# A change to a kernel

A Trainium2 kernel in raw Bass. Each change is traced through the code before it is run; then its result is given, and at the end why.

## The inputs

The reference program's inputs, by name, type and shape:

~~~text
L0_attn_x: float32 [2, 1024, 128]
L0_attn_wq: float32 [128, 128]
L0_attn_bq: float32 [128]
L0_attn_wk: float32 [128, 128]
L0_attn_bk: float32 [128]
L0_attn_wv: float32 [128, 128]
L0_attn_bv: float32 [128]
L0_attn_wo: float32 [128, 128]
L0_attn_bo: float32 [128]
L0_ffn_w1_w: float32 [512, 128]
L0_ffn_w1_s: float32 [512]
L0_ffn_w2_w: float32 [512, 128]
L0_ffn_w2_s: float32 [512]
L0_ffn_h1_w: float32 [512, 512]
L0_ffn_h1_s: float32 [512]
L0_ffn_h2_w: float32 [512, 512]
L0_ffn_h2_s: float32 [512]
L0_ffn_w3_w: float32 [128, 512]
L0_ffn_w3_s: float32 [128]
~~~

## The kernel

This version passes the check below. Parts that the changes do not touch are left out, as marked.

~~~python
from contextlib import ExitStack
import concourse.bass as bass
from concourse import mybir
ALU = mybir.AluOpType
ACT = mybir.ActivationFunctionType
AX = mybir.AxisListType
F32 = mybir.dt.float32
F32R = mybir.dt.float32r
BF16 = mybir.dt.bfloat16
P = 128
B, L, D = 2, 1024, 128
H, DH = 16, 8
HID = 512
TOK = B * L
SCALE = 1.0 / H ** 0.5
EPS = 1e-5
C = 512
NC_ = TOK // C
HG = 4
NG = H // HG
G_ALL = B * NG
QC = L // C
ARENA = 16512
SLOT_BYTES = 16384
LATE_AT = ARENA + 6 * SLOT_BYTES + TOK * 4 + 3 * D * 4
U_ALL = G_ALL * QC
KT = L // P
PARTS = 3
HALVES = 2
ROWS = DH * HALVES * HALVES
GROUP = 64
MROWS = GROUP
TROWS = MROWS - PARTS
PAIR = HG // 2
QT = C // P
TURNS = HG * QT
LEAD = 14
RUN = 3
AHEAD = 2 * (TURNS + LEAD)
WHOLE = TURNS + LEAD - RUN
RUN_BEFORE = 2
FOLD = 3
FOLD_BANKS = (6, 1)
PER = 4
STEPS = PER * KT
ITERS = U_ALL // PER
LOAD_INC = [16 * 8, 16 * 4]
STORE_INC = 16 * HALVES
MROW_INC = 32
MT = HID // P
TILES = C // P
FIRST_BANKS, LATE_BANKS = [7, 0, 6, 1], (4, 5)
MAX_BANK = 2
JOB_BANKS = [0, 1, 6, 7]
STEPS_ALL = U_ALL * KT
SCORES = U_ALL * KT * HG
RUN_COLS = C * RUN // HG
RUNS = (2 * U_ALL * TURNS - AHEAD + RUN - 1) // RUN
TAIL = (RUN * (RUNS + RUN_BEFORE)) // HG
GROUPS_ALL = RUNS + STEPS_ALL - (TAIL - 1)
TURN_AT = {min((2 * TURNS * (w + 1) - 1 - AHEAD) // RUN + 3, RUNS): w for w in range(1, U_ALL)}
def heads(n):
    return ((1, 0, 3, 2), (1, 3, 0, 2))[n // HG >= TAIL][n % HG]
def scores_of(g):
    if g < RUNS:
        return range(RUN * (g + RUN_BEFORE), min(RUN * (g + RUN_BEFORE + 1), TAIL * HG))
    k = g - RUNS + TAIL - 1
    return range((k + 1) * HG, min((k + 2) * HG, SCORES))
def turn_halves(g):
    return range(AHEAD + RUN * g, min(AHEAD + RUN * (g + 1), 2 * U_ALL * TURNS)) if g < RUNS else range(0)
def pieces_of(g):
    if g < 0:
        return []
    if g >= RUNS:
        k = g - RUNS + TAIL - 1
        return [(k, 0, C)]
    c0, c1 = RUN_COLS * g, RUN_COLS * (g + 1) if g < RUNS - 1 else (TAIL - 1) * C
    return [(k, max(c0 - k * C, 0), min(c1 - k * C, C)) for k in range(c0 // C, (c1 - 1) // C + 1)]
def unit_from(g):
    return next((k // KT for k, c0, _ in pieces_of(g) if c0 == 0 and k % KT == 0), None)
def unit_to(g):
    return next((k // KT for k, _, c1 in pieces_of(g) if c1 == C and k % KT == KT - 1), None)
def bank_plan():
    order, last, plan = FIRST_BANKS[:-1], {}, {}
    held = FIRST_BANKS[-1]
    def place(key):
        bank = order.pop(0)
        order.append(bank)
        plan[key] = bank, last.get(bank)
        last[bank] = key
    place(("max", 0))
    for g in range(-RUN_BEFORE, GROUPS_ALL):
        if g in TURN_AT and g < RUNS:
            place(("max", TURN_AT[g]))
        for n in scores_of(g):
            if n == TAIL * HG:
                order[:0] = LATE_BANKS
                last.update({bank: ("reduced", 2 * U_ALL * TURNS) for bank in LATE_BANKS})
            place(("score", n))
        if g in TURN_AT and g >= RUNS:
            place(("max", TURN_AT[g]))
        w = unit_from(g)
        if w == 0:
            plan["pv", w] = held, None
        elif w is not None:
            place(("pv", w))
            order.remove(plan["pv", w][0])
            order.insert(0 if g >= RUNS else len(order), held)
            last[held] = ("unit", w - 1)
            held = plan["pv", w][0]
    return plan
PLAN = bank_plan()
WO_BANK, X1T_BANK, INEXACT_BANK = [2, 3, 6, 7], [2, 3, 6, 7], 2
GATE_BANKS, GELU_BANK = [(0, 2, 6), (0, 2, 4)], 4
W3_BANK, BACK_BANK = [6, 6, 0, 6, 2], [7, 7, 1, 7, 3]
SLICE = {"w1": 0, "w2": 1, "h1": 2, "h2": 2 + MT, "w3": 2 + 2 * MT}
SLICES = 3 + 2 * MT
LATE = SLICES + TOK // P * D // HID
PIECE = LATE // (ITERS - 1)
FLAGGED, FOLDS = 8, 7
W_STEPS = range(0, 2 * SLICES, 2)
W_RUNS = [RUNS - 26 + 5 * n // 2 for n in range(SLICES)]
STAGES = [(name, 2 * b + c) for b in range(B) for name in ("gate", "h1", "h2") for c in range(2)]
SLOT = dict(zip(STAGES, (0, 1, 2, 3, 0, 1, 2, 3, 0, 1, 2, 3)))
GELUS = [s for s in STAGES if s[0] != "gate"]
RING = 4
MOVES = [(0, 0, 8), (1, 0, 6), (1, 6, 7), (1, 7, 8)]
MOVED = [16 * HG * ((u1 - u0 + QC - 1) // QC) for _, u0, u1 in MOVES]
PIECES = [(0, 0, 4), (1, 0, 4), (2, 0, 4), (3, 0, 2), (3, 2, 4)]
JOBS = [("k", 0), ("k", 1), ("q", 0), ("q", 1), ("k", 2), ("k", 3), ("q", 2), ("q", 3)]
EARLY = 4
WARM, FILL = 9, 2
def gate_bank(c, m):
    return GATE_BANKS[c // QC][(c % QC * MT + m) % 3]
def head_of(t):
    return 2 * (t % 2) + t % TURNS // (2 * QT), t % TURNS // 2 % QT
def fold_bank(t):
    return MAX_BANK + (t + WHOLE) % 4
def build(nc, xT, wqT, wkT, wvT, woT, bq, bk, bv, bo, late,
          w1s, w2s, h1s, h2s, w3s, k_dram, q_dram, d_dram, den_dram, out):
    with ExitStack() as ctx:
        def sb(name, shape, dt=F32):
            return ctx.enter_context(nc.sbuf_tensor(name, shape, dt))
        def sem(name):
            return ctx.enter_context(nc.semaphore(name))
        arena = [sb(f"arena{n}", [P, PARTS * MT * TOK], BF16) for n in range(2)]
        xT_sb = sb("xT_sb", [P, TOK])
        wq_sb, wk_sb, wv_sb = (sb(f"w{n}_sb", [P, D]) for n in "qkv")
        wo_sb = wq_sb
        late_sb = sb("late_sb", [P, LATE, HID])
        w_sb = late_sb[:, 0:SLICES, :]
        xres = late_sb[:, SLICES:LATE, :].rearrange("p n (a d) -> p (n a) d", d=D)
        w_high = sb("w_high", [P, SLICES, HID])
        kd = w_high[:, 0:PAIR, :].bitcast(F32R)
        kd_part = [w_high[:, PAIR + j, :] for j in range(HALVES)]
        w_low = nc.alloc_sbuf_tensor_at("w_low", [P, SLICES, HID], F32, offset=LATE_AT)
        bq_sb, bk_sb = sb("bq_sb", [P, 1]), sb("bk_sb", [P, 1])
        bv_bc, bo_bc = (sb(n, [P, D]) for n in ("bv_bc", "bo_bc"))
        s3_sb = sb("s3_sb", [P, 1])
        s_sb = {n: sb(f"{n}_sb", [P, MT]) for n in ("w1s", "w2s", "h1s", "h2s")}
        ident, ident_bf = sb("ident", [P, P]), sb("ident_bf", [P, P], BF16)
        hid = [nc.alloc_sbuf_tensor_at(f"hid{n}", [P, HALVES, MT, C], F32, offset=at)
               for n, at in enumerate((ARENA, ARENA + SLOT_BYTES, ARENA + 2 * SLOT_BYTES, ARENA + 5 * SLOT_BYTES))]
        qx = nc.alloc_sbuf_tensor_at("qx", [P, 2, QC, PAIR, C], F32R, offset=ARENA)
        kx = nc.alloc_sbuf_tensor_at("kx", [P, 2, PAIR, L], F32R, offset=ARENA + 2 * QC * PAIR * C * 4)
        low = arena[0][:, 8 * PAIR * L:].bitcast(F32).rearrange("p (n t) -> p n t", n=2)
        attn = arena[1][:, 0:2 * U_ALL * C].bitcast(F32).rearrange("p (u c) -> p u c", c=C)
        wk_neg = attn[:, 2, 0:D]
        def over_sb(t):
            return attn[:, U_ALL - 4 + t % 4, :]
        probs_2 = arena[1][:, 2 * U_ALL * C:].bitcast(F32).rearrange("p (s h c) -> p s h c", s=2, h=HG)
        prt = sb("prt", [P, 4 * TOK], BF16)
        high = prt[:, 0:4 * TOK].bitcast(F32).rearrange("p (n t) -> p n t", n=2)
        part = {n: (high[:, a], low[:, a]) for a, n in enumerate("qk")}
        proj = late_sb[:, 0:4, :]
        den = prt[:, 0:2 * TOK].bitcast(F32)
        x1T = prt[:, 2 * TOK:4 * TOK].bitcast(F32).rearrange("p (s j t) -> p s j t", s=2, j=HALVES)
        attn_c = xT_sb
        den_c = [sb(f"den_c{n}", [P, (u1 - u0) * C * HG // P]) for n, (_, u0, u1) in enumerate(MOVES)]
        v_sb = sb("v_sb", [P, G_ALL, KT, HG * DH])
        v_pad = sb("v_pad", [P, 2, KT, HG, 32])
        gate, zT = (v_pad[:, :, :, :, :].rearrange("p s k h e -> p (s k h e)")[:, n * 2 * C:(n + 1) * 2 * C]
                    .rearrange("p (s c) -> p s c", s=2) for n in range(2))
        negmax = sb("negmax", [P, 2, 2, TURNS])
        negmin = sb("negmin", [P, 2, TURNS])
        zeros = sb("zeros", [P, TURNS])
# ... lines 187 to 191 left out
        def probs(k):
            if k >= TAIL:
                return probs_2[:, (k - TAIL) % 2]
            return hf if k % 3 == 2 else probs_2[:, k % 3]
        nonzero = hf[:, :, :].rearrange("p n c -> p (n c)").bitcast(BF16)\
            .rearrange("p (n c) -> p n c", c=HID)
        ones = sb("ones", [P, 1], BF16)
        inexact = sb("inexact", [1, 1], mybir.dt.int32)
        z = sb("z", [P, 2, TILES, D])
        any_more = sb("any_more", [1, 1])
        warmed = sb("warmed", [P, 1])
        stats, mv = sb("stats", [P, TILES, 6]), sb("mv", [P, 2, TILES, 2])
        veps, rstd, power = sb("veps", [P, 2, TILES]), sb("rstd", [P, 2, TILES]), sb("power", [P, TILES])
        ps = ctx.enter_context(nc.psum_tensor("ps", [P, 8, C], F32))
        def turned(w):
            return ps[:, PLAN["max", w][0], :].bitcast(BF16)[:, 0:P]
        in_x = [sem(f"in_x{c}") for c in range(NC_)]
        in_k, in_q, in_v = sem("in_k"), sem("in_q"), sem("in_v")
# ... lines 210 to 247 left out
        exp_done = sem("exp_done")
        pv_done = sem("pv_done")
        unit_out = sem("unit_out")
        moved = [sem(f"moved{n}") for n in range(len(MOVES))]
# ... lines 252 to 261 left out
        inexact_set = sem("inexact_set")
        chunk_normed = sem("chunk_normed")
        wo_done = sem("wo_done")
        z_ready = sem("z_ready")
        stats_ready = sem("stats_ready")
        var_ready = sem("var_ready")
        pow_step = sem("pow_step")
        rstd_ready = sem("rstd_ready")
        x1_ready = sem("x1_ready")
        x1_turned = sem("x1_turned")
        x1_split = sem("x1_split")
        tile_mm = sem("tile_mm")
        silu_done = sem("silu_done")
# ... lines 275 to 285 left out
        def half(t):
            return t.bitcast(F32R)
        def tile_before(stage, m):
            n = STAGES.index(stage)
            if n == 0:
                return []
            name, c = STAGES[n - 1]
            if name == "gate":
                return [(gate_ready, c * MT + m + 1)]
            return [(gelu_ready, GELUS.index((name, c)) * MT + m + 1)]
        block = ctx.enter_context(nc.Block())
        @block.sync
        def _(sp):
# ... lines 299 to 307 left out
            def store_k(b, j, g0, g1, done):
                rows = slice(g0 * HG * DH, g1 * HG * DH)
                sp.dma_start(k_dram[b * NG + g0:b * NG + g1, :, :, j].rearrange("g h d t -> (g h d) t"),
                             part["k"][j][rows, b * L:(b + 1) * L]).then_inc(done, 16)
            def store_q(c, i, g0, g1, done):
                b, qc = c // QC, c % QC
                rows = slice(g0 * HG * DH, g1 * HG * DH)
                sp.dma_start(q_dram[i, qc, b * NG + g0:b * NG + g1].rearrange("g h d j t -> (g h d) j t"),
                             part["q"][i][rows, c * C:(c + 1) * C].unsqueeze(1)
                             .broadcast_to([(g1 - g0) * HG * DH, HALVES, C])).then_inc(done, 16)
            def load_k(g, slot, t0, t1, done):
                for r in range(2):
                    for i in range(HALVES):
                        at = r * GROUP + i * HALVES * DH
                        src = k_dram[bass.ds(g, 1), r * PAIR:(r + 1) * PAIR].rearrange("o h d j t -> (o d j) h t")
                        sp.dma_start(kx[at:at + HALVES * DH, slot, :, t0:t1].bitcast(F32), src[:, :, t0:t1])\
                          .then_inc(done, 16)
            def load_q(g, slot, qc):
                for r in range(2):
                    for i in range(HALVES):
                        at = r * GROUP + i * HALVES * DH
                        src = q_dram[i, qc, bass.ds(g, 1), r * PAIR:(r + 1) * PAIR]\
                            .rearrange("o h d j t -> (o d j) h t")
                        sp.dma_start(qx[at:at + HALVES * DH, slot, qc].bitcast(F32), src)\
                          .then_inc(rows_in[slot][qc], 16)
            def load_max(i, w):
                slot, qc = w // QC % 2, w % QC
                sp.wait_ge(max_copied, i * PER + w + 1)
                for r in range(2):
                    sp.dma_start(qx[r * GROUP + TROWS:r * GROUP + MROWS, slot, qc].bitcast(F32)
                                 .rearrange("i h t -> i (h t)"),
                                 mT[PARTS * TURNS // 2 * r:PARTS * TURNS // 2 * (r + 1), w % 2, :])\
                      .then_inc(mrow_in[w % 2], 16)
# ... lines 341 to 392 left out
            with sp.Fori(0, ITERS - 1) as i:
# ... lines 394 to 396 left out
                for slot in range(2):
                    base, g = i * (STEPS * HG) + slot * 2 * KT * HG, i * 2 + slot + 2
                    sp.wait_ge(scores, base + KT * HG)
                    load_q(g, slot, 0)
# ... lines 401 to 408 left out
            def gather(n):
                b, u0, u1 = MOVES[n]
                sp.wait_ge(unit_out, b * 8 + u1 + 1)
                for j in range(HG):
                    row = attn[32 * j + DH:32 * j + DH + 1, b * 8 + u0:b * 8 + u1, :]
                    sp.dma_start(den_c[n][32 * j:32 * j + 32, :],
                                 row.rearrange("o u c -> o (u c)").rearrange("o (x y) -> o x y", x=32))\
                      .then_inc(den_in[n], 16)
            def spread(n):
                b, u0, u1 = MOVES[n]
                sp.wait_ge(den_ready, n + 1)
                g0, g1 = u0 // QC, (u1 + QC - 1) // QC
                t0, t1 = (0, L) if u1 - u0 >= QC else (u0 % QC * C, u0 % QC * C + C)
                dram = den_dram[b, :, g0:g1, t0:t1]
                sp.dma_start(dram, den_c[n][:, :]).then_inc(den_out, 16)
                sp.wait_ge(den_out, 16 * n + 16)
                for g in range(g0, g1):
                    sp.dma_start(den[g * HG * DH:(g + 1) * HG * DH, b * L + t0:b * L + t1],
                                 dram[:, g - g0].unsqueeze(1).broadcast_to([HG, DH, t1 - t0]))\
                      .then_inc(den_back[n], 16)
            def move(n):
                b, u0, u1 = MOVES[n]
                sp.wait_ge(unit_out, b * 8 + u1 + 1)
                for g in range(u0 // QC, (u1 + QC - 1) // QC):
                    q0, q1 = max(u0, g * QC), min(u1, g * QC + QC)
                    for j in range(HG):
                        sp.dma_start(attn_c[(g * HG + j) * DH:(g * HG + j + 1) * DH,
                                            b * L + (q0 - g * QC) * C:b * L + (q1 - g * QC) * C],
                                     attn[32 * j:32 * j + DH, b * 8 + q0:b * 8 + q1, :]
                                     .rearrange("d u c -> d (u c)")).then_inc(moved[n], 16)
# ... lines 439 to 453 left out
            out_t = out.rearrange("(t p) d -> p t d", p=P)
            def store(n, c, t0, t1):
                sp.wait_ge(out_ready, n + 1)
                at = bass.ds(c * TILES + t0, t1 - t0)
                sp.dma_start(out_t[:, at, :], xres[:, at, :]).then_inc(out_in, 16)
            for n, (c, t0, t1) in enumerate(PIECES):
                store(n, c, t0, t1)
            sp.wait_ge(out_in, 16 * len(PIECES))
        @block.scalar
        def _(act):
            act.dma_start(wk_sb[:], wkT).then_inc(in_k, 16)
            act.dma_start(wq_sb[:], wqT).then_inc(in_q, 16)
            def warm(func):
                nc.scalar.activation(warmed[:], zeros[:, 0:1], func)
            act.wait_ge(zeros_set, 1)
            nc.scalar.activation(warmed[:], zeros[:, 0:1], ACT.Exp).then_inc(unit_out, 1)
            def bias(name):
                return (bq_sb if name == "q" else bk_sb)[:, 0:1]
            def store_q_first(i):
                act.dma_start(q_dram[i, 0, 0:1].rearrange("g h d j t -> (g h d) j t"),
                              part["q"][i][0:HG * DH, 0:C].unsqueeze(1).broadcast_to([HG * DH, HALVES, C]))\
                   .then_inc(q_first, 16)
# ... lines 476 to 505 left out
            def exp(n):
                act.wait_ge(scores, n + 1)
                nc.scalar.activation(probs(n // HG)[:, heads(n), :], ps[:, PLAN["score", n][0], :], ACT.Exp,
                                     scale=SCALE).then_inc(exp_done, 1)
            attn_flat = arena[1][:, 0:2 * U_ALL * C].bitcast(F32)
            def copy_max(w):
                act.wait_ge(max_turned, w + 1)
                nc.scalar.activation(mT[:, w % 2, :], turned(w), ACT.Copy).then_inc(max_copied, 1)
            def copy_unit(w):
                act.wait_ge(pv_done, (w + 1) * KT)
                nc.scalar.activation(attn_flat[:, w * C:(w + 1) * C], ps[:, PLAN["pv", w][0], :], ACT.Copy)\
                   .then_inc(unit_out, 1)
            def copy_over(t):
                act.wait_ge(max_scores, 2 * t + 3 - (t - FOLD) % 2)
                if t >= FOLD + 4:
                    act.wait_ge(max_taken, 2 * (t - 3))
                nc.scalar.activation(over_sb(t), ps[:, FOLD_BANKS[t % 2], :], ACT.Relu).then_inc(over, 1)
# ... lines 523 to 526 left out
            for g in range(-RUN_BEFORE, GROUPS_ALL):
                if g in TURN_AT and g < RUNS:
                    copy_max(TURN_AT[g])
                if g > RUNS and unit_to(g - 1) is not None:
                    late_unit = unit_to(g - 1)
                else:
                    late_unit = None
                for n in scores_of(g):
                    exp(n)
                    if g >= RUNS and n % HG == 1:
                        if late_unit is not None:
                            copy_unit(late_unit)
                        if g in TURN_AT:
                            copy_max(TURN_AT[g])
                if g < RUNS and unit_to(g) is not None:
                    copy_unit(unit_to(g))
                if g in W_RUNS:
# ... lines 544 to 549 left out
            def silu(c, m):
                n = c * MT + m
                act.wait_ge(tile_mm, STAGES.index(("gate", c)) * MT + m + 1)
                if n >= 2:
                    act.wait_ge(gated, n - 1)
                nc.scalar.activation(gate[:, m % 2, :], ps[:, gate_bank(c, m), :], ACT.Silu,
                                     scale=s_sb["w1s"][:, m:m + 1]).then_inc(silu_done, 1)
            def round_gate(c, m):
                act.wait_ge(gated, c * MT + m + 1)
                nc.scalar.activation(half(hid[SLOT["gate", c]][:, 0, m, :]), hf[:, m % RING, :],
                                     ACT.Copy).then_inc(gate_high, 1)
            def gelu(name, c, m):
                act.wait_ge(tile_mm, STAGES.index((name, c)) * MT + m + 1)
                for done, count in tile_before((name, c), m):
                    act.wait_ge(done, count)
                bank, scale = ps[:, GELU_BANK + m % 2, :], s_sb[name + "s"][:, m:m + 1]
                nc.scalar.activation(hf[:, m % RING, :], bank, ACT.Gelu, scale=scale).then_inc(gelu_done, 1)
                nc.scalar.activation(half(hid[SLOT[name, c]][:, 0, m, :]), bank, ACT.Gelu, scale=scale)\
                  .then_inc(gelu_done, 1)
            def scale_out(n):
                c, t0, t1 = PIECES[n]
                act.wait_ge(w3_done, n + 1)
                if n >= 2:
                    act.wait_ge(w3_back, n - 1)
                nc.scalar.activation(zT[:, n % 2, 0:(t1 - t0) * P], ps[:, W3_BANK[n], 0:(t1 - t0) * P], ACT.Identity,
                                     scale=s3_sb[:, 0:1]).then_inc(w3_scaled, 1)
            def gate_chunk(c):
                for m in range(MT):
                    silu(c, m)
                    if (c, m) in ((1, MT - 1), (3, MT - 1)):
                        warm(ACT.Gelu)
                    if m % 2 == 1:
                        round_gate(c, m - 1)
            def gelu_chunk(name, c):
                for m in range(MT):
                    gelu(name, c, m)
# ... lines 586 to 605 left out
        def _(pool):
# ... lines 607 to 628 left out
            def stage_v(g, slot):
                nc.gpsimd.tensor_copy(
                    v_pad[:, slot, :, :, 0:DH],
                    v_sb[:, :, :, :].rearrange("p g k (h d) -> p (g k) h d", h=HG)[:, bass.ds(g * KT, KT), :, :]
                ).then_inc(v_staged, 1)
# ... lines 634 to 662 left out
            def left_w(n):
                pool.wait_ge(w_rounded, n + 1)
                nc.gpsimd.tensor_tensor(half(w_low[:, n, :]), w_sb[:, n, :], w_high[:, n, :],
                                        ALU.subtract).then_inc(w_left, 1)
            with pool.Fori(0, ITERS - 1) as i:
                split_max(i, 1)
                split_max(i, 2)
                pool.wait_ge(pv_done, i * STEPS + STEPS // 2)
                stage_v(i * 2 + 2, 0)
                split_max(i, 3)
                split_max(i, 4)
                pool.wait_ge(pv_done, i * STEPS + STEPS)
                stage_v(i * 2 + 3, 1)
            def rstds(n, slot, k):
                pool.wait_ge(var_ready, n + 1)
                nc.gpsimd.tensor_scalar(veps[:, slot, 0:k], mv[:, slot, 0:k, 1], EPS, None, ALU.add)\
                  .then_inc(pow_step, 1)
                pool.wait_ge(pow_step, n + 1)
                nc.gpsimd.tensor_tensor(rstd[:, slot, 0:k], veps[:, slot, 0:k], power[:, 0:k], ALU.pow)\
                  .then_inc(rstd_ready, 1)
            def left_gate(c):
                dst = hid[SLOT["gate", c]]
                for m in range(MT):
                    pool.wait_ge((gate_high, gate_high_odd)[m % 2], (c * MT + m) // 2 + 1)
                    if m % 2 == 1:
                        pool.wait_ge(gated, c * MT + m + 1)
                    nc.gpsimd.tensor_tensor(half(dst[:, 1, m, :]), hf[:, m % RING, :], dst[:, 0, m, :],
                                            ALU.subtract).then_inc(gate_ready, 1)
            for k in range(STEPS):
                if k % KT == 3 and k // KT + 1 < PER:
                    split_max(ITERS - 1, k // KT + 1)
                if k in W_STEPS:
# ... lines 695 to 700 left out
            for c in (0, 1):
                rstds(c, c % 2, TILES)
            left_gate(0)
            left_gate(1)
            rstds(2, 0, TILES)
            rstds(3, 1, TILES)
            left_gate(2)
            left_gate(3)
            rstds(NC_, 0, TILES)
            for n in range(1, len(PIECES)):
                c, t0, t1 = PIECES[n]
                rstds(n + NC_, n % 2, t1 - t0)
        @block.vector
        def _(dve):
            def split(n):
                name, c = JOBS[n]
                at = slice(c * C, (c + 1) * C)
                dve.wait_ge(split_high, n + 1)
                nc.vector.scalar_tensor_tensor(
                    out=part[name][1][:, at].bitcast(F32R), in0=ps[:, JOB_BANKS[n % 4], :],
                    scalar=(bq_sb if name == "q" else bk_sb)[:, 0:1], in1=part[name][0][:, at],
                    op0=ALU.add, op1=ALU.subtract).then_inc(split_low, 1)
            def no_rows(slot):
                for r in range(2):
                    at = slice(r * GROUP + ROWS, (r + 1) * GROUP)
                    nc.vector.memset(qx[at, slot].bitcast(F32), 0.0).then_inc(rows_set, 1)
# ... lines 727 to 736 left out
            for c in range(NC_):
                dve.wait_ge(v_proj, c + 1)
                b, k0 = c // (NC_ // B), (c % (NC_ // B)) * TILES
                nc.vector.tensor_tensor(
                    v_sb[:, b * NG:(b + 1) * NG, k0:k0 + TILES, :],
                    ps[:, MAX_BANK + c, :].rearrange("p (t g e) -> p g t e", t=TILES, g=NG),
                    bv_bc[:, :].rearrange("p (g e) -> p g e", g=NG).unsqueeze(2)
                    .broadcast_to([P, NG, TILES, HG * DH]),
                    ALU.add).then_inc(v_ready, 1)
            def turn(t):
                dve.wait_ge(max_scores, 2 * t + 2)
                bank = MAX_BANK + 2 * (t % 2)
                h, q = head_of(t)
                nc.vector.tensor_reduce(negmax[:, t // TURNS % 2, 0, h * QT + q:h * QT + q + 1],
                                        ps[:, bank:bank + 2, :], AX.XY, ALU.max, negate=True)\
                  .then_inc(max_taken, 2)
            def turn_folded(t):
                dve.wait_ge(over, t - FOLD + 1)
                h, q = head_of(t)
                nc.vector.tensor_tensor_reduce(over_sb(t), ps[:, fold_bank(t), :], over_sb(t),
                                               -1.0, 3.0e38, ALU.add, ALU.min,
                                               negmax[:, t // TURNS % 2, 0, h * QT + q:h * QT + q + 1])\
                  .then_inc(max_taken, 2)
            def turn_half(i, m):
                dve.wait_ge(max_scores, i * (2 * PER * TURNS) + m + 1)
                t = m // 2
                h, q = head_of(t % (PER * TURNS) + PER * TURNS)
                nc.vector.tensor_reduce(negmax[:, t // TURNS % 2, m % 2, h * QT + q:h * QT + q + 1],
                                        ps[:, MAX_BANK + m % 4, :], AX.X, ALU.max, negate=True)\
                  .then_inc(max_taken, 1)
            def larger(i, w):
                dve.wait_ge(max_taken, i * (2 * PER * TURNS) + (w + 1) * 2 * TURNS)
                if w > 0:
                    dve.wait_ge(max_split, i * PER + w)
                nc.vector.tensor_tensor(negmin[:, w % 2, :], negmax[:, w % 2, 0, :], negmax[:, w % 2, 1, :],
                                        ALU.min).then_inc(max_ready, 1)
# ... lines 773 to 781 left out
            def turn_halves_from(i, m0, m1):
                for m in range(m0, m1):
                    turn_half(i, m)
                    if m % (2 * TURNS) == 0:
                        larger(i, m // (2 * TURNS) - 1)
            with dve.Fori(0, ITERS - 1) as i:
                turn_halves_from(i, 2 * WHOLE, 2 * WHOLE + 2 * PER * TURNS)
            def invert(n):
                dve.wait_ge(den_in[n], 64)
                nc.vector.reciprocal(den_c[n][:], den_c[n][:]).then_inc(den_ready, 1)
            def norm(c):
                if c == 0:
                    dve.wait_ge(den_back[0], 16 * NG)
                    dve.wait_ge(moved[0], MOVED[0])
                if c == QC:
                    dve.wait_ge(den_back[1], 16 * (NG - 1))
                    dve.wait_ge(moved[1], MOVED[1])
                if c >= QC:
                    dve.wait_ge(den_back[c], 16)
                    dve.wait_ge(moved[c], MOVED[c])
                at = slice(c * C, (c + 1) * C)
                nc.vector.tensor_tensor(attn_c[:, at], attn_c[:, at], den[:, at], ALU.mult)\
                  .then_inc(chunk_normed, 1)
            def flag(n0, n1, at, done):
                dve.wait_ge(w_left, n1)
                nc.vector.tensor_scalar(nonzero[:, at:at + n1 - n0, :], w_low[:, n0:n1, :], 0.0, None,
                                        ALU.not_equal).then_inc(flagged, 1)
                dve.wait_ge(flagged, done)
            def fold(n, done):
                nc.vector.tensor_tensor(nonzero[:, 0:n, :], nonzero[:, 0:n, :], nonzero[:, n:2 * n, :],
                                        ALU.add).then_inc(flagged, 1)
                dve.wait_ge(flagged, done)
            def statistics(n, slot, psum, add):
                tiles = add.shape[1]
                zc = z[:, slot, 0:tiles]
                nc.vector.tensor_tensor(zc, psum.rearrange("p (t d) -> p t d", t=tiles), add, ALU.add)\
                  .then_inc(z_ready, 1)
                dve.wait_ge(z_ready, n + 1)
                for t in range(tiles):
                    ins = nc.vector.bn_stats(stats[:, t, :], zc[:, t, :])
                ins.then_inc(stats_ready, 1)
                dve.wait_ge(stats_ready, n + 1)
                for t in range(tiles):
                    ins = nc.vector.bn_aggr(mv[:, slot, t, :], stats[:, t, :])
                ins.then_inc(var_ready, 1)
            def normalize(n, slot, dst):
                dve.wait_ge(rstd_ready, n + 1)
                for t in range(dst.shape[1]):
                    ins = nc.vector.tensor_scalar(dst[:, t, :], z[:, slot, t, :], mv[:, slot, t, 0:1],
                                                  rstd[:, slot, t:t + 1], ALU.subtract, ALU.mult)
                return ins
            def first_stats(c):
                dve.wait_ge(wo_done, c + 1)
                if c == 0:
                    dve.wait_ge(xres_ready, 1)
                statistics(c, c % 2, ps[:, WO_BANK[c], :], xres[:, c * TILES:(c + 1) * TILES, :])
            def first_apply(c):
                if c == 0:
                    dve.wait_ge(v_staged, G_ALL)
                normalize(c, c % 2, x1[:, c * TILES:(c + 1) * TILES, :]).then_inc(x1_ready, 1)
            def split_x1(c):
                bank = ps[:, X1T_BANK[c], :]
                dve.wait_ge(x1_turned, c + 1)
                if c >= 2:
                    dve.wait_ge(tile_mm, (STAGES.index(("gate", c - 2)) + 1) * MT)
                nc.vector.tensor_copy(half(x1T[:, c % 2, 0, :]), bank).then_inc(x1_split, 1)
                dve.wait_ge(x1_split, 2 * c + 1)
                nc.vector.tensor_tensor(half(x1T[:, c % 2, 1, :]), bank, x1T[:, c % 2, 0, :], ALU.subtract)\
                  .then_inc(x1_split, 1)
            def gate_tile_out(out, c, m):
                return nc.vector.scalar_tensor_tensor(
                    out=out, in0=ps[:, gate_bank(c, m) + 1, :], scalar=s_sb["w2s"][:, m:m + 1],
                    in1=gate[:, m % 2, :], op0=ALU.mult, op1=ALU.mult)
            def gate_tile(c, m):
                n = c * MT + m
                dve.wait_ge(silu_done, n + 1)
                for done, count in tile_before(("gate", c), m):
                    dve.wait_ge(done, count)
                if m % 2 == 1:
                    gate_tile_out(half(hid[SLOT["gate", c]][:, 0, m, :]), c, m).then_inc(gate_high_odd, 1)
                gate_tile_out(hf[:, m % RING, :], c, m).then_inc(gated, 1)
            def left_gelu(name, c, m):
                n, dst = GELUS.index((name, c)) * MT + m, hid[SLOT[name, c]]
                dve.wait_ge(gelu_done, 2 * n + 2)
                nc.vector.tensor_tensor(half(dst[:, 1, m, :]), hf[:, m % RING, :], dst[:, 0, m, :],
                                        ALU.subtract).then_inc(gelu_ready, 1)
            turn_halves_from(ITERS - 1, 2 * WHOLE, 2 * WHOLE + 4 * KT)
            invert(0)
            turn_halves_from(ITERS - 1, 2 * WHOLE + 4 * KT, 2 * PER * TURNS)
            larger(ITERS - 1, PER - 1)
            dve.wait_ge(max_split, U_ALL)
            norm(0)
            norm(1)
            first_stats(0)
            first_stats(1)
            invert(1)
            first_apply(0)
            first_apply(1)
            flag(0, FLAGGED, 0, 1)
            fold(4, 2)
            split_x1(0)
            split_x1(1)
            fold(2, 3)
            fold(1, 4)
            flag(FLAGGED, SLICES, 1, 5)
            fold(2, 6)
            fold(1, 7)
            dve.wait_ge(counted, 1)
            nc.vector.tensor_reduce(any_more[:], ps[0:1, INEXACT_BANK, :], AX.X, ALU.max)\
              .then_inc(flagged, 1)
            dve.wait_ge(flagged, FOLDS + 1)
            nc.vector.tensor_scalar(inexact[:], any_more[:], 0.0, None, ALU.is_gt).then_inc(inexact_set, 1)
            invert(2)
            dve.wait_ge(in_ffn, 80)
            for m in range(MT):
                gate_tile(0, m)
            invert(3)
            gate_tile(1, 0)
            gate_tile(1, 1)
            gate_tile(1, 2)
            gate_tile(1, 3)
            norm(2)
            for m in range(MT):
                left_gelu("h1", 0, m)
                if m == 2:
                    first_stats(2)
            norm(3)
            first_apply(2)
            for m in range(MT):
                left_gelu("h1", 1, m)
                if m == 2:
                    first_stats(3)
            first_apply(3)
            for m in range(MT):
                left_gelu("h2", 0, m)
                if m == 0:
                    split_x1(2)
            for m in range(MT):
                left_gelu("h2", 1, m)
                if m == 0:
                    split_x1(3)
            def last_stats(n):
                c, t0, t1 = PIECES[n]
                dve.wait_ge(w3_back, n + 1)
                statistics(n + NC_, n % 2, ps[:, BACK_BANK[n], 0:(t1 - t0) * P],
                           x1[:, c * TILES + t0:c * TILES + t1, :])
            def last_apply(n):
                c, t0, t1 = PIECES[n]
                normalize(n + NC_, n % 2, xres[:, c * TILES + t0:c * TILES + t1, :]).then_inc(out_ready, 1)
            for c in (2, 3):
                for m in range(MT):
                    gate_tile(c, m)
            last_stats(0)
            for m in range(MT):
                left_gelu("h1", 2, m)
                if m == 2:
                    last_stats(1)
            last_apply(0)
            for stage in (("h1", 3), ("h2", 2), ("h2", 3)):
                for m in range(MT):
                    if (stage, m) == (("h1", 3), 1):
                        last_apply(1)
                    if (stage, m) == (("h2", 3), 2):
                        last_stats(2)
                    left_gelu(*stage, m)
            last_apply(2)
            last_stats(3)
            dve.wait_ge(out_ready, 3)
            last_stats(4)
            last_apply(3)
            last_apply(4)
        @block.tensor
        def _(pe):
            def busy(n, bank, cols=C):
                for _ in range(n):
                    nc.tensor.matmul(ps[:, bank, 0:cols], nonzero[:, 0, 0:P], nonzero[:, 0, 0:cols],
                                     start=True, stop=True)
            def job(n):
                name, c = JOBS[n]
                pe.wait_ge(in_x[c], 16)
                if n == EARLY:
                    pe.wait_ge(apart_low, 1)
                if n >= EARLY:
                    pe.wait_ge(split_low, n - EARLY + 1)
                nc.tensor.matmul(ps[:, JOB_BANKS[n % 4], :], (wq_sb if name == "q" else wk_sb)[:],
                                 xT_sb[:, c * C:(c + 1) * C], start=True, stop=True).then_inc(job_done, 1)
# ... lines 968 to 981 left out
            for c in range(NC_):
                pe.wait_ge(in_x[c], 16)
                for t in range(TILES):
                    ins = nc.tensor.matmul(ps[:, MAX_BANK + c, t * P:(t + 1) * P],
                                           xT_sb[:, c * C + t * P:c * C + (t + 1) * P], wv_sb[:],
                                           start=True, stop=True)
                ins.then_inc(v_proj, 1)
            for n in range(EARLY, len(JOBS)):
                job(n)
            pe.wait_ge(proj_ready, 1)
            busy(FILL, FIRST_BANKS[1])
            def turn_half(m):
# ... lines 994 to 998 left out
                elif m >= 4:
                    pe.wait_ge(max_taken, m - 3)
                if part == 1 and t % (QC * TURNS) == 0 and t >= PER * TURNS:
                    pe.wait_ge(rows_late[slot], t // (PER * TURNS) * LOAD_INC[1])
                if part == 0:
# ... lines 1004 to 1009 left out
            def rows_of(t):
                slot, qc, (h, q) = t // (QC * TURNS) % 2, t // TURNS % QC, head_of(t)
                at, h = slice(h // PAIR * GROUP, h // PAIR * GROUP + TROWS), h % PAIR
                return at, h, qx[at, slot, qc, h, q * P:(q + 1) * P]
            def fold_first(t):
                at, h, rows = rows_of(t)
                pe.wait_ge(max_taken, 2 * (t - 3) if t >= FOLD + 4 else 2 * (FOLD - (fold_bank(t) - MAX_BANK) // 2))
                if t % TURNS == 0:
                    pe.wait_ge(rows_in[0][t // TURNS % QC], LOAD_INC[t // TURNS % QC])
                nc.tensor.matmul(ps[:, fold_bank(t), :], rows, kx[at, 0, h, 0:C], start=True, stop=True)\
                  .then_inc(max_scores, 1)
            def fold_apart(t):
                at, h, rows = rows_of(t)
                if t >= FOLD + 2:
                    pe.wait_ge(over, t - 1 - FOLD)
                nc.tensor.matmul(ps[:, FOLD_BANKS[t % 2], :], rows, kd[at, h, :], start=True, stop=True)\
                  .then_inc(max_scores, 1)
            def bank_free(prior):
                if prior is None:
                    return
                kind, n = prior
                if kind == "max":
                    pe.wait_ge(max_copied, n + 1)
                elif kind == "score":
                    pe.wait_ge(exp_done, n + 1)
                elif kind == "unit":
                    pe.wait_ge(unit_out, n + 2)
                else:
                    pe.wait_ge(max_taken, n)
            def turn_max(w):
                pe.wait_ge(max_split, w + 1)
                bank_free(PLAN["max", w][1])
                nc.tensor.transpose(turned(w), mpart[:, w % 2, :], ident_bf[:])\
                  .then_inc(max_turned, 1)
            def score(n):
                w, kt, h = n // (KT * HG), n // HG % KT, heads(n)
                slot, qc = w // QC % 2, w % QC
                bank, prior = PLAN["score", n]
                bank_free(prior)
                if n % (KT * HG) == 0:
                    pe.wait_ge(mrow_in[w % 2], (w // 2 + 1) * MROW_INC)
                at = slice(h // PAIR * GROUP, h // PAIR * GROUP + MROWS)
                nc.tensor.matmul(ps[:, bank, :], kx[at, slot, h % PAIR, kt * P:(kt + 1) * P],
                                 qx[at, slot, qc, h % PAIR, :], start=True, stop=True)\
                  .then_inc(scores, 1)
            def product(k, c0, c1):
                w, kt = k // KT, k % KT
                if c0 == 0:
                    if kt == 0 and w % QC == 0:
                        pe.wait_ge(v_staged, w // QC + 1)
                    pe.wait_ge(exp_done, k * HG + HG)
                    if kt == 0:
                        bank_free(PLAN["pv", w][1])
                for n in range(HG):
                    ins = nc.tensor.matmul(ps[32 * n:32 * n + 32, PLAN["pv", w][0], c0:c1],
                                           v_pad[:, w // QC % 2, kt, n, :], probs(k)[:, n, c0:c1],
                                           start=(kt == 0 and c0 == 0), stop=(kt == KT - 1 and c1 == C),
                                           tile_position=(0, 32 * n))
                if c1 == C:
                    ins.then_inc(pv_done, 1)
            pe.wait_ge(v_ready, NC_)
            pe.wait_ge(rows_set, 2)
            pe.wait_ge(ones_set, 3)
            for t in range(FOLD):
                turn_half(2 * t)
                turn_half(2 * t + 1)
                busy(1, FIRST_BANKS[1])
                busy(1, FIRST_BANKS[1], C // 2)
            pe.wait_ge(kd_set, 2)
            pe.wait_ge(kd_in, LOAD_INC[1])
            pe.wait_ge(proj_ready, EARLY)
            for t in range(FOLD, WHOLE, 2):
                fold_first(t)
                fold_first(t + 1)
                fold_apart(t)
                fold_apart(t + 1)
                busy(1, FIRST_BANKS[1])
                busy(1, FIRST_BANKS[1], C // 2)
                if t == TURNS + 3:
                    pe.wait_ge(ident_ready, 3)
                    turn_max(0)
            pe.wait_ge(rows_set, 4)
            pe.wait_ge(ones_set, 5)
            pe.wait_ge(over, WHOLE - FOLD)
            def out_proj(c):
                pe.wait_ge(chunk_normed, c + 1)
                if c == 0:
                    pe.wait_ge(in_mid, 32)
                    pe.wait_ge(max_taken, 2 * U_ALL * TURNS)
                if c == 2:
                    pe.wait_ge(unit_out, U_ALL + 1)
                    pe.wait_ge(gated, MT + 2)
                if c == 3:
                    pe.wait_ge(gated, MT + 2)
                for t in range(TILES):
                    at = slice(c * C + t * P, c * C + (t + 1) * P)
                    ins = nc.tensor.matmul(ps[:, WO_BANK[c], t * P:(t + 1) * P], attn_c[:, at], wo_sb[:],
                                           start=True, stop=True)
                ins.then_inc(wo_done, 1)
            def turn_x1(c):
                pe.wait_ge(x1_ready, c + 1)
                for t in range(TILES):
                    ins = nc.tensor.transpose(ps[:, X1T_BANK[c], t * P:(t + 1) * P],
                                              x1[:, c * TILES + t, :], ident[:])
                ins.then_inc(x1_turned, 1)
            def count():
                pe.wait_ge(flagged, FOLDS)
                pe.wait_ge(x1_split, 1)
                nc.tensor.matmul(ps[0:1, INEXACT_BANK, :], ones[:], nonzero[:, 0, :],
                                 start=True, stop=True).then_inc(counted, 1)
            BEHIND = {STEPS - 11: (out_proj, 0), STEPS - 10: (out_proj, 1),
                      STEPS - 7: (turn_x1, 0), STEPS - 6: (turn_x1, 1), STEPS - 3: (count,)}
            for g in range(-RUN_BEFORE, GROUPS_ALL):
                if g in TURN_AT and g < RUNS:
                    turn_max(TURN_AT[g])
                halves, ns = turn_halves(g), scores_of(g)
                for x in range(max(len(halves), len(ns))):
                    if x < len(halves):
                        turn_half(halves[x])
                    if x < len(ns):
                        score(ns[x])
                if g in TURN_AT and g >= RUNS:
                    turn_max(TURN_AT[g])
                for piece in pieces_of(g):
                    product(*piece)
                k = g - RUNS + TAIL - 1 - STEPS * (ITERS - 1)
                if g >= RUNS and k in BEHIND:
                    stage, *of = BEHIND[k]
                    stage(*of)
            pe.wait_ge(inexact_set, 1)
            more_parts = pe.value_load(inexact[0:1, 0:1], min_val=0, max_val=1)
            def product_sums(dsts, ks, operands, done, each=True):
                def product(n, a, j, k, start, stop):
                    stationary, moving = operands(n, a, j, k)
                    return nc.tensor.matmul(dsts[n], half(stationary), half(moving), start=start, stop=stop)
                for k in range(ks):
                    for n in range(len(dsts)):
                        for j in range(HALVES):
                            if (k, j) != (ks - 1, HALVES - 1):
                                product(n, 0, j, k, k + j == 0, False)
                with pe.If(more_parts > 0):
                    for k in range(ks):
                        for n in range(len(dsts)):
                            for j in range(HALVES):
                                product(n, 1, j, k, False, False)
                for n in range(len(dsts)):
                    ins = product(n, 0, HALVES - 1, ks - 1, False, True)
                    if each or n == len(dsts) - 1:
                        ins.then_inc(done, 1)
            def weight(a, n, cols):
                return (w_high, w_low)[a][:, n, cols]
            def gate_tile(c, m):
                n = c * MT + m
                if m == 0:
                    pe.wait_ge(x1_split, 2 * c + 2)
                nth = n % (QC * MT)
                if nth >= 3:
                    pe.wait_ge(gated, n - 2)
                if n == 2:
                    pe.wait_ge(unit_out, U_ALL + 1)
                elif nth == 2:
                    pe.wait_ge(gelu_done, 2 * 2 * QC * MT)
                cols, bank = slice(m * P, (m + 1) * P), gate_bank(c, m)
                product_sums([ps[:, bank, :], ps[:, bank + 1, :]], 1,
                             lambda n, a, j, k: (weight(a, SLICE[("w1", "w2")[n]], cols), x1T[:, c % 2, j, :]), tile_mm, each=False)
            def gelu_tile(name, c, m):
                cols, n = slice(m * P, (m + 1) * P), GELUS.index((name, c)) * MT + m
                before = ("gate" if name == "h1" else "h1", c)
                src = hid[SLOT[before]]
                if n >= 2:
                    pe.wait_ge(gelu_done, 2 * n - 2)
                if (name, c, m) == ("h1", QC, 0):
                    pe.wait_ge(gated, (QC + 1) * MT + 2)
                def operands(_, a, j, k):
                    if m == 0 and a == 0 and j == 0:
                        if name == "h1":
                            pe.wait_ge(gate_ready, c * MT + k + 1)
                        else:
                            pe.wait_ge(gelu_ready, GELUS.index(before) * MT + k + 1)
                    return weight(a, SLICE[name] + k, cols), src[:, j, k, :]
                product_sums([ps[:, GELU_BANK + m % 2, :]], MT, operands, tile_mm)
            def w3_products(*pieces):
                c = PIECES[pieces[0]][0]
                src = hid[SLOT["h2", c]]
                if 0 in pieces:
                    pe.wait_ge(x1_split, 2 * NC_)
                if 1 in pieces:
                    pe.wait_ge(w3_scaled, 1)
                if 3 in pieces:
                    pe.wait_ge(w3_scaled, 2)
                def operands(n, a, j, k):
                    _, t0, t1 = PIECES[pieces[n]]
                    tile = GELUS.index(("h2", c)) * MT + k
                    if n == 0 and a == 0 and j == 0:
                        pe.wait_ge(gelu_done, 2 * tile + 2)
                    if n == 0 and j == 1 and (a == 0 or k == MT - 1):
                        pe.wait_ge(gelu_ready, tile + 1)
                    return weight(a, SLICE["w3"], slice(k * D, (k + 1) * D)), src[:, j, k, t0 * P:t1 * P]
                product_sums([ps[:, W3_BANK[n], 0:(PIECES[n][2] - PIECES[n][1]) * P] for n in pieces], MT, operands,
                             w3_done)
            def w3_turn_back(n):
                c, t0, t1 = PIECES[n]
                pe.wait_ge(w3_scaled, n + 1)
                if n in (1, 3):
                    pe.wait_ge(z_ready, NC_ + (1 if n == 1 else 2))
                for t in range(t1 - t0):
                    at = slice(t * P, (t + 1) * P)
                    ins = nc.tensor.transpose(ps[:, BACK_BANK[n], at], zT[:, n % 2, at], ident[:])
                ins.then_inc(w3_back, 1)
            AFTER = {("h1", 0, 1): (out_proj, 2), ("h1", 1, 1): (out_proj, 3),
                     ("h1", 1, 3): (turn_x1, 2), ("h2", 0, 3): (turn_x1, 3),
                     ("gate", 2, 3): (w3_turn_back, 0), ("h1", 2, 1): (w3_turn_back, 1),
                     ("h2", 3, 1): (w3_products, 2), ("h2", 3, 2): (w3_turn_back, 2)}
            for name, c in STAGES:
                if name == "gate" and c >= 2:
                    w3_products(c - 2)
                for m in range(MT):
                    if name == "gate":
                        gate_tile(c, m)
                    else:
                        gelu_tile(name, c, m)
# ... lines 1231 to 1236 left out
def kernel(L0_attn_x, L0_attn_wq, L0_attn_bq, L0_attn_wk, L0_attn_bk, L0_attn_wv, L0_attn_bv,
# ... lines 1238 to 1242 left out
    def columns(v, n):
        return np.ascontiguousarray(np.asarray(v).reshape(n, -1).T)
    def turned(w):
        return np.ascontiguousarray(np.asarray(w).T)
    def rows(a):
        return a.reshape(-1, P, a.shape[1]).transpose(1, 0, 2).reshape(P, -1)
# ... lines 1249 to 1263 left out
    args = {n: nc.dram_tensor(f"in_{n}", a.shape, F32, kind="ExternalInput").ap() for n, a in arrays.items()}
    k_dram = nc.dram_tensor("parts_k", (G_ALL, HG, DH, HALVES, L), F32, kind="Internal").ap()
    q_dram = nc.dram_tensor("parts_q", (HALVES, QC, G_ALL, HG, DH, HALVES, C), F32, kind="Internal").ap()
    d_dram = nc.dram_tensor("parts_d", (HG, DH, HALVES, C), F32, kind="Internal").ap()
    den_dram = nc.dram_tensor("den", (B, HG, NG, L), F32, kind="Internal").ap()
    out = nc.dram_tensor("out", (TOK, D), F32, kind="ExternalOutput").ap()
# ... lines 1270 to 1273 left out
~~~

## The check

Each version is built for the chip and then run in the instruction-level simulator with its race detector on. The run must end, and the outputs must be finite and agree with the reference within bounds. A version can fail by a data race, a semaphore race, a deadlock, NaN or inf, wrong values, a read of memory that it has not written, or a refusal by the build. The simulator fills memory that was never written with NaN and refuses most reads of bytes that still belong to an earlier tile.

## Change 1, to the kernel above

~~~diff
--- before.py
+++ after.py
@@ -118,6 +118,7 @@
 LATE = SLICES + TOK // P * D // HID
 PIECE = LATE // (ITERS - 1)
 FLAGGED, FOLDS = 8, 7
+HF_STEPS = max(k for k in range(TAIL) if k % 3 == 2) + 1
 W_STEPS = range(0, 2 * SLICES, 2)
 W_RUNS = [RUNS - 26 + 5 * n // 2 for n in range(SLICES)]
 STAGES = [(name, 2 * b + c) for b in range(B) for name in ("gate", "h1", "h2") for c in range(2)]
@@ -872,25 +873,26 @@
             dve.wait_ge(max_split, U_ALL)
             norm(0)
             norm(1)
-            first_stats(0)
-            first_stats(1)
-            invert(1)
-            first_apply(0)
-            first_apply(1)
+            dve.wait_ge(pv_done, HF_STEPS)
             flag(0, FLAGGED, 0, 1)
             fold(4, 2)
-            split_x1(0)
-            split_x1(1)
             fold(2, 3)
             fold(1, 4)
             flag(FLAGGED, SLICES, 1, 5)
             fold(2, 6)
             fold(1, 7)
+            invert(1)
+            first_stats(0)
+            first_apply(0)
+            split_x1(0)
+            first_stats(1)
+            first_apply(1)
             dve.wait_ge(counted, 1)
             nc.vector.tensor_reduce(any_more[:], ps[0:1, INEXACT_BANK, :], AX.X, ALU.max)\
               .then_inc(flagged, 1)
             dve.wait_ge(flagged, FOLDS + 1)
             nc.vector.tensor_scalar(inexact[:], any_more[:], 0.0, None, ALU.is_gt).then_inc(inexact_set, 1)
+            split_x1(1)
             invert(2)
             dve.wait_ge(in_ffn, 80)
             for m in range(MT):
@@ -1091,9 +1093,10 @@
             pe.wait_ge(rows_set, 4)
             pe.wait_ge(ones_set, 5)
             pe.wait_ge(over, WHOLE - FOLD)
-            def out_proj(c):
-                pe.wait_ge(chunk_normed, c + 1)
-                if c == 0:
+            def out_proj(c, t0=0, t1=TILES):
+                if t0 == 0:
+                    pe.wait_ge(chunk_normed, c + 1)
+                if c == 0 and t0 == 0:
                     pe.wait_ge(in_mid, 32)
                     pe.wait_ge(max_taken, 2 * U_ALL * TURNS)
                 if c == 2:
@@ -1101,24 +1104,28 @@
                     pe.wait_ge(gated, MT + 2)
                 if c == 3:
                     pe.wait_ge(gated, MT + 2)
-                for t in range(TILES):
+                for t in range(t0, t1):
                     at = slice(c * C + t * P, c * C + (t + 1) * P)
                     ins = nc.tensor.matmul(ps[:, WO_BANK[c], t * P:(t + 1) * P], attn_c[:, at], wo_sb[:],
                                            start=True, stop=True)
-                ins.then_inc(wo_done, 1)
-            def turn_x1(c):
-                pe.wait_ge(x1_ready, c + 1)
-                for t in range(TILES):
+                if t1 == TILES:
+                    ins.then_inc(wo_done, 1)
+            def turn_x1(c, t0=0, t1=TILES):
+                if t0 == 0:
+                    pe.wait_ge(x1_ready, c + 1)
+                for t in range(t0, t1):
                     ins = nc.tensor.transpose(ps[:, X1T_BANK[c], t * P:(t + 1) * P],
                                               x1[:, c * TILES + t, :], ident[:])
-                ins.then_inc(x1_turned, 1)
+                if t1 == TILES:
+                    ins.then_inc(x1_turned, 1)
             def count():
                 pe.wait_ge(flagged, FOLDS)
-                pe.wait_ge(x1_split, 1)
+                pe.wait_ge(x1_split, 2)
                 nc.tensor.matmul(ps[0:1, INEXACT_BANK, :], ones[:], nonzero[:, 0, :],
                                  start=True, stop=True).then_inc(counted, 1)
-            BEHIND = {STEPS - 11: (out_proj, 0), STEPS - 10: (out_proj, 1),
-                      STEPS - 7: (turn_x1, 0), STEPS - 6: (turn_x1, 1), STEPS - 3: (count,)}
+            BEHIND = {STEPS - 14 + t: (out_proj, t // TILES, t % TILES, t % TILES + 1) for t in range(2 * TILES)}
+            BEHIND.update({STEPS - 6: (turn_x1, 0, 0, 2), STEPS - 5: (turn_x1, 0, 2, TILES), STEPS - 4: (count,),
+                           STEPS - 3: (turn_x1, 1, 0, 2), STEPS - 2: (turn_x1, 1, 2, TILES)})
             for g in range(-RUN_BEFORE, GROUPS_ALL):
                 if g in TURN_AT and g < RUNS:
                     turn_max(TURN_AT[g])
@@ -1162,6 +1169,8 @@
                 n = c * MT + m
                 if m == 0:
                     pe.wait_ge(x1_split, 2 * c + 2)
+                if n == 1:
+                    pe.wait_ge(x1_split, 4)
                 nth = n % (QC * MT)
                 if nth >= 3:
                     pe.wait_ge(gated, n - 2)
~~~

### Trace

1. The diff, hunk by hunk.
 - New `HF_STEPS`, built from `TAIL`.
 - Vector: adds `wait_ge(pv_done, HF_STEPS)`. The flag/fold block (`nonzero`, which is `hf`) moves ahead of `invert(1)` and both `first_stats`. `split_x1(0)` moves before `first_stats(1)`, and `split_x1(1)` after the `inexact` write.
 - Tensor: `out_proj` and `turn_x1` take a tile range, with the wait on the first tile and the increment on the last (banks 2, 3; `wo_done`, `x1_turned`).
 - Tensor: `count` waits `x1_split` 2, and `BEHIND` is re-spread over more steps.
 - Tensor: gate tile n == 1 waits `x1_split` 4.

2. Constants. TURNS = 16, AHEAD = 60, RUNS = (512 - 60 + 2)//3 = 151, TAIL = 459//4 = 114, GROUPS_ALL = 151 + 128 - 113 = 166. The largest k below 114 with k % 3 == 2 is 113, so HF_STEPS = 114. In the tensor loop the local step is g - 134: g = 151 gives 17 and g = 165 gives 31. The new keys run 18 to 25 for `out_proj`, then 26, 27, 28, 29, 30. All lie in 17..31, none collides, and every entry is reached.

3. Is `hf` free when `flag(0, 8, 0, 1)` writes it? `probs(k)` returns `hf` only for k < 114 with k % 3 == 2, and from 114 on uses `probs_2`. The last user is step 113, whose exps precede its product by `pe.wait_ge(exp_done, k * HG + HG)`. At g = 151, `pieces_of` gives (113, 0, 512), so c1 == C and that product raises `pv_done` to 114. The Trainium skill's TensorE page says matmuls start and end in program order, so the increment on the last of the four heads covers the other three. Formerly `wo_done`, reached at local step 21, gave this order. The added wait replaces it exactly. `pv_done` is never reset in the printed lines, and the pool waits on it with absolute counts, so 114 has one meaning.

4. Do the flags still count correctly? `flagged` rises 1 (flag), 2, 3, 4 (folds of 4, 2, 1), 5 (flag of three slices to 1..3), 6, 7. The sequence and each `done` are unchanged; only the foreign calls between them are gone. `w_left` 8 and 11 come from the pool's steps up to 20, before its `rstds`. Lines 695 to 700 are left out. Even if they follow `pv_done` as far as step 20, what the tensor engine at steps 18 to 25 needs from the vector engine is `chunk_normed` and `max_taken`, which the vector engine raised before the flags. No cycle shows here.

5. `out_proj(0)` now begins at step 18 rather than 21. It waits `chunk_normed` 1, `in_mid` 32 and `max_taken` 512. `norm(0)` follows `max_split` 16, and `turn_max(15)` at g = 151 already demands that, so it precedes step 18. `den_back[0]` and `moved[0]` need only units 0 to 7. The `in_mid` loads are on unprinted lines. Units 13 and 14 end at steps 111 and 119 (local 15 and 23), so no unit ends between local steps 18 and 21 for such a load to hang on. Banks 2 and 3 served the maxima, whose last read is covered by 512, and `PLAN` hands out only 7, 0, 6, 1, 4, 5.

6. Split ranges. For t = 0..7 the tuple is (t//4, t%4, t%4 + 1). The wait occurs at t0 = 0, the increment when t1 = 4, so `wo_done` reaches 1 at step 21 and 2 at step 25. Every tile has `start=True` and accumulates nothing, so clearing the bank's bits four times is harmless. Calls (out_proj, 2), (out_proj, 3), (turn_x1, 2) and (turn_x1, 3) keep defaults covering all four tiles with wait and increment.

7. Vector and tensor interleaving from step 21. Vector: flags, `invert(1)` (den_in[1], from gather(1), wants `unit_out` 15, hence unit 13, done earlier), `first_stats(0)` on `wo_done` 1, `first_apply(0)` raising `x1_ready` to 1. Tensor steps 26, 27: transposes into bank 2, `x1_turned` 1. The vector's read of bank 2 in `first_stats(0)` precedes `x1_ready`, through `z_ready` and the pool's rstd. Vector then runs `split_x1(0)`, `x1_split` 1 and 2. Tensor step 28: `count` waits `flagged` 7 and `x1_split` 2. Vector: `first_stats(1)` on `wo_done` 2 (step 25), `first_apply(1)`, `x1_ready` 2, then waits `counted`. No call waits for a later one on the other engine.

8. Can `count` damage bank 2? INEXACT_BANK = 2 = X1T_BANK[0]. Both reads of that bank by `split_x1(0)` are finished at `x1_split` 2. The former value 1 would have covered only the first read; the raised threshold also excludes overlap with the subtraction.

9. Steps 29 and 30 write bank 3 after `x1_ready` 2, which follows `first_stats(1)`'s read of it. Meanwhile the vector engine reads bank 2, so different banks are in use. `x1_turned` 2 arrives at step 30; `split_x1(1)` waits for it only after raising `inexact_set`, so the tensor's wait on `inexact_set` after the loop is met.

10. Now `inexact_set` no longer implies `split_x1(1)`. Which gate tile can overwrite bank 3 early? GATE_BANKS[0] = (0, 2, 6): n = 0 writes 0 and 1 and reads x1T slot 0 (wait `x1_split` 2); n = 1 writes 2 and 3. Without order the split's reads of bank 3 would collide. `if n == 1: pe.wait_ge(x1_split, 4)` closes this. Bank 2's reduce is closed by `inexact_set`. Tile n = 4 (banks 2, 3; slot 1) comes later and waits 4 itself.

11. Vector reuse. `z` and `mv` slots are c % 2, so `first_apply(0)` before `first_stats(1)` is disjoint. `stats` is shared, but `rstd_ready` 1 implies `var_ready` 1, so the aggregation read it before refilling. Pool `rstds(0)`, `rstds(1)` follow the same order. `first_apply(0)` still waits `v_staged` 8. `hf` is rewritten by `gate_tile(0, 0)` only after `counted`, so `count` has read `nonzero[:, 0, :]`.

12. Weighing. No order was lost that a new line does not restore, all counts agree, and no cycle appears. The riskiest access is the earlier `flag` write into `hf`, closed by `dve.wait_ge(pv_done, HF_STEPS)`; next is gate tile 1 on bank 3, closed by `x1_split` 4. The remaining doubt rests on the left-out lines. The forecast is that the version passes.

Verdict before the run: it passes the check (chance of passing: 88 in 100).

### Result

The version passed the check. It also gave the right result on a Trainium2 chip.

## Why change 1 passed

A near version failed with a data race:

~~~text
PsumBankConflict: PSUM bank conflict (core 0): PE WRITE(ps) and the earlier DVE READ(ps) both use PSUM bank 3, partitions 0-31, and nothing orders them: the earlier instruction is DVE instruction #581 and engine PE is only synchronized with DVE instructions through #579.
Prior Instruction I-2990 : DVE TensorTensor wait:S[x1_split]>=3 out=[dt.float32r@prt_set+3584:[[4096, 128], [1, 512]]] in=[dt.float32@ps_set+1536:[[4096, 128], [1, 512]], dt.float32@prt_set+3072:[[4096, 128], [1, 512]]] op=AluOpType.subtract  update:S[x1_split]++1
[cut]
~~~

From that version to this one:

~~~diff
--- before.py
+++ after.py
@@ -1170,4 +1170,6 @@
                 if m == 0:
                     pe.wait_ge(x1_split, 2 * c + 2)
+                if n == 1:
+                    pe.wait_ge(x1_split, 4)
                 nth = n % (QC * MT)
                 if nth >= 3:
~~~

The riskiest effect of the change is on PSUM bank 3. `split_x1(1)` used to stand among the folds of the flag work, so it was ahead of `inexact_set`; it now follows that increment. The tensor engine's `pe.wait_ge(inexact_set, 1)` therefore no longer covers its two reads of `X1T_BANK[1]`, which is bank 3. Gate tile n = 0 uses banks 0 and 1, but n = 1 uses `GATE_BANKS[0][1]` = 2 and, for the second product, bank 3. Its only other ordering on `x1_split` is the value 2 taken at m == 0, which covers `split_x1(0)` alone.

`if n == 1: pe.wait_ge(x1_split, 4)` supplies the missing order: 4 is reached when the subtraction of `split_x1(1)` has finished.

The near version lacks exactly those two lines. Its message names a PE write to bank 3 against a DVE `TensorTensor` subtract that waits `x1_split>=3` and increments `x1_split`: the second instruction of `split_x1(1)`. PE was synchronized only through #579 and the read is #581. The rule is on the Trainium skill's PSUM page: two engines on one bank and quadrant at once collide, so accesses must be ordered by bank. That page measures such collisions as errors on trn2; no chip run of the near version is shown.

The trace in hindsight. The forecast was right. Step 10 decided it: it found that `inexact_set` no longer implies `split_x1(1)`, that n = 1 writes banks 2 and 3, and that the wait for 4 closes this; the near version's message confirms it. Step 12 ranked this second, behind the `hf` write of step 3.

Step 5 holds when recounted: `TURN_AT` for w = 15 gives min((511 - 60)//3 + 3, 151) = min(153, 151) = 151, so `turn_max(15)` does stand at g = 151, and units 13 and 14 do end at steps 111 and 119. 

Steps 4 and 5 leaned on left-out lines for `w_left` and `in_mid`; the pass settles those doubts in the simulator, and the chip run gave the right result.

To carry over. When a reader of a PSUM bank is moved past the semaphore increment that another engine used as its all-clear, find that engine's next write to the same bank and check that some wait there covers the moved read's own completion.
